# A change to a kernel

A Trainium2 kernel in Tile. Each change is traced through the code before it is run; then its result is given, and at the end why.

## The inputs

The reference program's inputs, by name, type and shape:

~~~text
x: float32 [8, 512, 256]
ctx_1024: float32 [8, 64, 256]
mask_BxSxS2_ik1: int32 [8, 512, 64]
L0_attn_W_q: float32 [256, 256]
L0_attn_W_k: float32 [256, 256]
L0_attn_W_v: float32 [256, 256]
L0_attn_W_o: float32 [256, 256]
L0_attn_W_down_kv: float32 [256, 64]
L0_attn_W_up_k: float32 [64, 256]
L0_attn_W_up_v: float32 [64, 256]
L0_ffn_W_exp: float32 [256, 1024]
L0_ffn_b_exp: float32 [1024]
L0_ffn_up_weights: float32 [10, 512, 2, 2]
L0_ffn_up_bias: float32 [1024]
L0_ffn_down_weights: float32 [10, 512, 2, 2]
L0_ffn_W_con: float32 [1024, 256]
L0_ffn_b_con: float32 [256]
L0_ffn_down_bias: float32 [256]
L1_attn_wq: float32 [1024, 256]
L1_attn_w_kv_down: float32 [128, 256]
L1_attn_w_k_up: float32 [1024, 128]
L1_attn_w_v_up: float32 [1024, 128]
L1_attn_wo: float32 [256, 1024]
L1_xattn_Wq1: float32 [256, 512]
L1_xattn_Wk1: float32 [256, 512]
L1_xattn_Wv1: float32 [256, 512]
L1_xattn_Wk2: float32 [256, 512]
L1_xattn_Wv2: float32 [256, 512]
L1_xattn_Wo: float32 [512, 256]
L1_xattn_bo: float32 [256]
L1_ffn_gamma: float32 [256]
L1_ffn_beta: float32 [256]
L1_ffn_router_w: float32 [8, 256]
L1_ffn_W1: float32 [8, 256, 1024]
L1_ffn_W2: float32 [8, 1024, 256]
~~~

## The kernel

This version passes the check below. Parts that the changes do not touch are left out, as marked.

~~~python
from contextlib import ExitStack, contextmanager
from functools import partial
import numpy as np
import concourse.bass as bass
import concourse.tile as tile
from concourse import mybir
from concourse._compat import with_exitstack
from concourse.masks import make_identity
F32 = mybir.dt.float32
I32 = mybir.dt.int32
AF = mybir.ActivationFunctionType
ALU = mybir.AluOpType
AX = mybir.AxisListType
PSUM = bass.MemoryType.PSUM
P = 128
S = 512
D = 256
S2 = 64
NT = S // P
KC = D // P
NEG = -1.0e30
LN_EPS = 1e-5
PE = mybir.EngineType.PE
ALL = {PE, mybir.EngineType.Activation, mybir.EngineType.DVE, mybir.EngineType.Pool}
SLOT = 2048
TILES = 2
def _pipeline(units, stages, later=None, pieces=1):
    units = list(units)
    stages = [s if isinstance(s, tuple) else (k, s) for k, s in enumerate(stages)]
    for step in range(len(units) + max(k for k, _ in stages)):
        for k, stage in stages:
            if 0 <= step - k < len(units):
                stage(*units[step - k])
        for _ in range(pieces):
            if later:
                later.pop(0)()
    while later:
        later.pop(0)()
@with_exitstack
def decoder_kernel(ctx: ExitStack, tc: tile.TileContext, a: dict, out: bass.AP):
    nc = tc.nc
    NB = a["x"].shape[0]
    NE = a["mo_w1"].shape[0]
    REGION = NB * S
    ETILES = REGION // P
    DOUBLES, SINGLES = 2 * REGION // (TILES * P), NE - 1
    EARLY = 2 * (REGION - S) // (TILES * P) - (NE - 1)
    ROW = D + NE + 1
    pe, act, dve, pool, sp = nc.tensor, nc.scalar, nc.vector, nc.gpsimd, nc.sync
    const = ctx.enter_context(tc.tile_pool(name="const", bufs=1))
    ring = ctx.enter_context(tc.tile_pool(name="ring", bufs=8))
    work = ctx.enter_context(tc.tile_pool(name="work", bufs=2))
    pp = {}
    @contextmanager
    def psum(name, s, t, o):
        pool_of = partial(tc.tile_pool, space=PSUM, reuse_waits="tile")
        with (
            pool_of(name=f"ps_s{name}", bufs=s) as pp["s"],
            pool_of(name=f"ps_t{name}", bufs=t) as pp["t"],
            pool_of(name=f"ps_o{name}", bufs=o) as pp["o"],
        ):
            pp["one"] = o == 1
            yield
    def phase(name):
        return tc.tile_pool(name=name, bufs=2, side="right", reuse_waits="tile")
    def slot(name):
        return ring.tile([P, SLOT], F32, tag="slot", name=name)
    def s_tile(name):
        return pp["s"].tile([P, 2, 512], F32, tag="s", name=name)
    def t_tile(name):
        return pp["t"].tile([P, 4, P], F32, tag="t", name=name)
    def o_tile(name):
        return pp["o"].tile([P, 512], F32, tag="o", name=name)
    def u_tile(name):
        return t_tile(name).rearrange("p i n -> p (i n)") if pp["one"] else o_tile(name)
    n_evac = [0]
    def evac(dst, src):
        n_evac[0] += 1
        if n_evac[0] % 2:
            dve.tensor_copy(dst, src)
        else:
            act.copy(dst, src)
    ident = const.tile([P, P], F32, name="ident")
    make_identity(nc, ident)
    mhalf = const.tile([P, NT], F32, name="mhalf")
    pool.memset(mhalf, -0.5)
    one = const.tile([1, 1], F32, name="one")
    pool.memset(one, 1.0)
    row16 = const.tile([P, 4], F32, name="row16")
# ... lines 90 to 93 left out
    aug = const.tile([P, 1], F32, name="aug")
    dve.tensor_reduce(aug, row16, AX.X, ALU.add)
    noaug = const.tile([P, 1], F32, name="noaug")
    dve.tensor_scalar(noaug, aug, -1.0, 1.0, ALU.mult, ALU.add)
    xs = [const.tile([P, NT, D], F32, name=f"x{b}") for b in range(NB)]
    def load_x(b):
        sp.dma_start(out=xs[b], in_=a["x"][b].rearrange("(i p) d -> p i d", p=P))
    load_x(0)
    def rows(w):
        return w.rearrange("(c p) n -> p c n", p=P)
# ... lines 104 to 113 left out
    wo0 = const.tile([P, KC, D], F32, name="wo0")
# ... lines 115 to 130 left out
    wup = slot("wup").rearrange("p (c n) -> p c n", c=KC)
# ... lines 132 to 134 left out
    upb = const.tile([P, 8], F32, name="upb")
    sp.dma_start(out=upb, in_=a["ff_upb"].rearrange("(c p) -> p c", p=P))
    dnb = const.tile([P, D], F32, name="dnb")
    dnb2 = work.tile([P, D], F32, tag="r", name="dnb2", bufs=1)
# ... lines 139 to 141 left out
    bo1 = const.tile([P, D], F32, name="bo1")
    sp.dma_start(out=bo1, in_=a["xa_bo"].partition_broadcast(P))
    ctxT = const.tile([P, KC, NB * S2], F32, name="ctxT")
    sp.dma_start(out=ctxT, in_=rows(a["ctxT"]))
    small = const.tile([P, 16], F32, name="small")
    sp.dma_start(out=small, in_=a["small"])
    hmask, rev = small[:, 0:8], small[:, 8:16]
    def transposed(dst, src, width=D):
        for c in range(width // P):
            t = t_tile("tT")
            for i in range(NT):
                pe.transpose(t[:, i, :], src[:, i, c * P : (c + 1) * P], ident)
            evac(dst[:, c, :], t.rearrange("p i n -> p (i n)"))
    def x_transposed(b):
        xT = work.tile([P, KC, S], F32, tag="xT", name="xT")
        transposed(xT, xs[b])
        return xT
    def normed(dst, r, on_act=False, then=None):
        st = work.tile([P, NT, 6], F32, tag="st", name="st")
        mv = work.tile([P, NT, 2], F32, tag="mv", name="mv")
        ve = work.tile([P, NT], F32, tag="ve", name="ve")
        rs = work.tile([P, NT], F32, tag="rs", name="rs")
        for i in range(NT):
            dve.bn_stats(st[:, i, :], r[:, i, :])
            dve.bn_aggr(mv[:, i, :], st[:, i, :])
        dve.tensor_scalar(ve, mv[:, :, 1], LN_EPS, None, ALU.add)
        pool.tensor_tensor(rs, ve, mhalf, ALU.pow)
        def scaling(held=lambda instruction: instruction):
            if on_act:
                dve.scalar_tensor_tensor(ve, mv[:, :, 0], -1.0, rs, ALU.mult, ALU.mult)
            for i in range(NT):
                if on_act:
                    held(
                        act.activation(dst[:, i, :], r[:, i, :], AF.Identity, bias=ve[:, i : i + 1], scale=rs[:, i : i + 1])
                    )
                    continue
                dve.tensor_scalar(
                    dst[:, i, :], r[:, i, :], mv[:, i, 0:1], rs[:, i : i + 1], ALU.subtract, ALU.mult
                )
        if then is None:
            scaling()
        else:
            then.append(scaling)
    def r_tile():
        return work.tile([P, NT, D], F32, tag="r", name="r", bufs=1)
    def project_and_norm(b, lhs, w, n, plus, later=None):
        r = r_tile()
        def piece(i2):
# ... lines 190 to 208 left out
    def p_tile(n=S, bufs=3):
        return ph.tile([P, 2, n], F32, tag="p", name="p", bufs=bufs)
    def pt_tile(bufs=2):
        return ph.tile([P, 2, NT, P], F32, tag="pt", name="pt", bufs=bufs)
    def col(name, n):
        return work.tile([P, n], F32, tag=name, name=name, bufs=4)
    def masked_softmax(s, p, m, n, scale, sums, at):
        nm = col("nm", 2)
        for j in range(2):
# ... lines 218 to 232 left out
    def probs_transposed(p, pt, n):
        for j in range(2):
            t = t_tile("tP")
            for k in range(n):
                pe.transpose(t[:, k, :], p[:, j, k * P : (k + 1) * P], ident)
            evac(pt[j], t[:, 0:n, :])
    def butterfly_ops(bfly, bias_row, ahead=4):
        def in_turn(*operands):
            tc.keep_in_program_order(pool.tensor_tensor(*operands))
        def coef(name, k, at, rows_):
            w = bfly.tile([P, 512], F32, tag="coef", name="coef", bufs=ahead + 1)
            sp.dma_start(out=w[0:rows_], in_=a[name][k, at].partition_broadcast(rows_))
            return w
        def stage(name, k, ys, cross):
# ... lines 247 to 249 left out
            for y, rows_, n in ys:
                v = y.rearrange("p c (k two s) -> p c k two s", two=2, s=stride)
                va, vb = [[v[:, c, :, j, :] for c in range(n)] for j in range(2)]
                def temp(name):
                    t = bfly.tile([P, KC, 512], F32, tag=name, name=name, bufs=1)
                    return [t[0:rows_, c].rearrange("p (k s) -> p k s", s=stride) for c in range(n)]
                def scaled_by(dst, src, w, rows_=rows_):
                    in_turn(dst, src, w[0:rows_].rearrange("p (k s) -> p k s", s=stride), ALU.mult)
# ... lines 258 to 264 left out
        def stages():
            row = bias_row.unsqueeze(1)
            for k in range(10):
                yield from stage("ff_upw", k, ((wup, P, KC), (row, 1, 1)), (1, 2))
            for k in reversed(range(10)):
                yield from stage("ff_dnw", k, ((wdnT, P, KC),), (2, 1))
        waiting, coefs, last = [], 0, None
        for fetch, run, mult in stages():
            waiting.append((fetch and fetch(), run, mult))
            coefs += fetch is not None
            while coefs == ahead:
                w, run, mult = waiting.pop(0)
                if w is not None:
                    last, coefs = w, coefs - 1
                run(*([last] if mult else []))
                yield
        for w, run, mult in waiting:
            last = w if w is not None else last
            run(*([last] if mult else []))
            yield
    live = {}
    def qk_tiles():
        q = ph.tile([P, S], F32, tag="q", name="q")
        k = ph.tile([P, S], F32, tag="k", name="k")
        return q, k
    def l0_prepare(b):
        def turn(c):
            if c == 0:
                live["xT", b] = work.tile([P, KC, S], F32, tag="xT", name="xT")
            t = t_tile("tT")
            for i in range(NT):
                pe.transpose(t[:, i, :], xs[b][:, i, c * P : (c + 1) * P], ident)
            act.copy(live["xT", b][:, c, :], t.rearrange("p i n -> p (i n)"))
        def latent():
            xT = live["xT", b]
            latT = work.tile([P, S], F32, tag="lat", name="lat")
            o = t_tile("o_lat").rearrange("p i n -> p (i n)")
            for k in range(KC):
                pe.matmul(o[0:64, :], lhsT=wlat[:, k, :], rhs=xT[:, k, :], start=(k == 0), stop=(k == KC - 1))
            act.copy(latT[0:64, :], o[0:64, :])
            live["lat", b] = latT
# ... lines 306 to 322 left out
    def l0_project(b, g):
        xT, latT = live["xT", b], live["lat", b]
        q, k = qk_tiles()
        s = s_tile("s_qk")
        for c in range(KC):
            pe.matmul(s[:, 0, :], lhsT=wq0[:, c, g * P : (g + 1) * P], rhs=xT[:, c, :], start=(c == 0), stop=(c == KC - 1))
        pe.matmul(s[:, 1, :], lhsT=wupk[:, g * P : (g + 1) * P], rhs=latT[0:64, :], start=True, stop=True)
        act.copy(q, s[:, 0, :])
        act.activation(k, s[:, 1, :], AF.Identity, bias=aug)
        live["qk", b, g] = q, k
        live["mx", b, g] = col("mx", 16).rearrange("p (i j) -> p i j", i=NT)
        live["diag", b, g] = diags[g % 2]
# ... lines 335 to 367 left out
    def l0_shift(b, g):
# ... lines 369 to 377 left out
        made = []
        for name, x, tab in (("kr", k, rise), ("kf", k, fall), ("qf", q, fall), ("qr", q, rise)):
            t = ph.tile([P, S], F32, tag=name, name=name)
# ... lines 381 to 383 left out
    def l0_probs(b, g, kt):
# ... lines 385 to 398 left out
        for s in s2:
            pt = ph.tile([P, 2, S], F32, tag="pt", name="pt", bufs=3)
# ... lines 401 to 403 left out
    def l0_values(b, g, kt):
# ... lines 405 to 417 left out
        if kt == NT - 1:
            oT = ph.tile([P, S], F32, tag="oT", name="oT", bufs=1)
# ... lines 420 to 422 left out
    def l0_finish(b, g):
        if g == 0:
            live["att", b] = work.tile([P, NT, D], F32, tag="att", name="att")
        oT, att = live.pop(("oT", b, g)), live["att", b]
# ... lines 427 to 432 left out
        dve.tensor_tensor(
            att[:, :, g * 64 : (g + 1) * 64].rearrange("p i (h n) -> p i h n", h=4),
            t[:, :, :, 0:16],
            rsum.unsqueeze(3).to_broadcast([P, NT, 4, 16]),
            ALU.mult,
        )
    def l0_output(b):
        made = {}
        def turn(c):
            if c == 0:
                if b == NB - 1:
                    made["aT"] = work.tile([P, KC, S], F32, tag="xT", name="aT")
                else:
                    made["aT"] = ph.tile([P, KC, S], F32, tag="aT", name="aT", bufs=1)
            aT = made["aT"]
            t = t_tile("tT")
            for i in range(NT):
                pe.transpose(t[:, i, :], live["att", b][:, i, c * P : (c + 1) * P], ident)
            act.copy(aT[:, c, :], t.rearrange("p i n -> p (i n)"))
        def product(i2):
            if i2 == 0:
                made["r"] = r_tile()
            aT, r = made["aT"], made["r"]
            o = t_tile("o_out").rearrange("p (j i) n -> p j (i n)", j=2)
            for j in range(2):
                i = 2 * i2 + j
                for c in range(KC):
                    pe.matmul(
                        o[:, j, :], lhsT=aT[:, c, i * P : (i + 1) * P], rhs=wo0[:, c, :], start=(c == 0), stop=(c == KC - 1)
                    )
            dve.tensor_tensor(r[:, 2 * i2 : 2 * i2 + 2, :], o, xs[b][:, 2 * i2 : 2 * i2 + 2, :], ALU.add)
            if i2 == 1:
                normed(xs[b], r, on_act=True, then=None if b == NB - 1 else scalings)
        return [partial(turn, 0), partial(turn, 1), partial(product, 0), partial(product, 1)]
    with tc.tile_pool(name="bfly", bufs=1, side="right") as bfly, phase("l0_self") as ph, psum("a", 3, 1, 1):
        vaug = [ph.tile([P, NT, 288], F32, name=f"vaug{n}", bufs=1) for n in range(2)]
        mneg = ph.tile([P, NT, P], F32, name="mneg", bufs=1)
        pool.memset(mneg, 0.0)
        for n in range(2):
            pool.memset(vaug[n], 1.0)
        scored = slot("scored").rearrange("p (h n) -> p h n", h=4)
        diags = [slot(f"diag{i}").rearrange("p (i h n) -> p i h n", i=NT, h=4) for i in range(2)]
        bias_row = bfly.tile([1, 1024], F32, name="bias_row")
        sp.dma_start(out=bias_row, in_=a["ff_bexp"].rearrange("(o n) -> o n", o=1))
        butterfly = butterfly_ops(bfly, bias_row)
        units = [(b, g) for b in range(NB) for g in range(4)]
        later, scalings = [], []
        with tc.manual_schedule(engines={PE}):
            turn0, turn1, latent, values = l0_prepare(0)
            turn0()
            turn1()
            dve.tensor_tensor(wkT, wkT, wvT, ALU.add)
            o = o_tile("o_wlat")
            for c in range(KC):
                for k in range(KC):
# ... lines 488 to 493 left out
                    )
            act.copy(wlat.rearrange("p c n -> p (c n)"), o[:, 0 : KC * 64])
            latent()
            l0_project(*units[0])
# ... lines 498 to 539 left out
        for piece in later:
            piece()
        for scaling in scalings:
            scaling()
        unfinished = l0_output(NB - 1)
        for _ in butterfly:
            pass
        o = o_tile("o_bias")
        for f in range(8):
            pe.matmul(o[:, f : f + 1], lhsT=bias_row[0:1, f * P : (f + 1) * P], rhs=one, start=True, stop=True)
        dve.tensor_tensor(upb, o[:, 0:8], upb, ALU.add)
    ctx.enter_context(psum("b", 2, 3, 1))
    wqT = slot("wqT").rearrange("p (c n) -> p c n", c=KC)
# ... lines 553 to 559 left out
    def weights_of_layer_1():
        sp.dma_start(out=wqT, in_=rows(a["at_wqT"]))
        sp.dma_start(out=wkdT, in_=rows(a["at_wkdT"]))
        sp.dma_start(out=wkuT, in_=a["at_wkuT"])
        sp.dma_start(out=wvuT, in_=a["at_wvuT"])
        sp.dma_start(out=cs[:, 0, :], in_=a["rope"][0])
        for h in range(0, P, 32):
            sp.dma_start(out=cs[h : h + 32, 1, :], in_=a["rope"][1][h ^ 32 : (h ^ 32) + 32, :])
        sp.dma_start(out=causal, in_=a["causal"])
    def nothing(*_):
        pass
    def turned_x(b):
        xT = work.tile([P, KC, S], F32, tag="xT", name="xT")
        for c in range(KC):
            t = t_tile("tT")
            for i in range(NT):
                pe.transpose(t[:, i, :], xs[b][:, i, c * P : (c + 1) * P], ident)
            act.copy(xT[:, c, :], t.rearrange("p i n -> p (i n)"))
        return xT
    def l0x_keys(b):
        bd = ph.tile([P, KC, 8, S2], F32, tag="bd", name="bd")
        for c in range(KC):
            pool.tensor_tensor(
                bd[:, c],
                ctxT[:, c, b * S2 : (b + 1) * S2].unsqueeze(1).to_broadcast([P, 8, S2]),
                hmask.unsqueeze(2).to_broadcast([P, 8, S2]),
                ALU.mult,
            )
        mi = ph.tile([P, NT, S2], I32, tag="mi", name="mi")
        sp.dma_start(out=mi, in_=a["mask"][b].rearrange("(i p) k -> p i k", p=P))
        bias = ph.tile([P, NT, S2], F32, tag="bias", name="bias")
        dve.tensor_scalar(bias, mi, 1.0, 4.0e9, ALU.subtract, ALU.mult)
        live["bd", b], live["bias", b] = bd, bias
    def l0x_scores(b, i):
        xT, bd, bias = live["xT", b], live["bd", b], live["bias", b]
        if i == 0:
            live["sums", b] = ph.tile([P, NT, 16], F32, tag="sums", name="sums")
        ss = [s_tile("s_xs") for _ in range(2)]
        for c in range(KC):
            for r in range(4):
                quarter = slice(32 * r, 32 * r + 32)
                pe.matmul(
                    ss[r // 2][:, r % 2, c * P : (c + 1) * P],
                    lhsT=xT[quarter, c, i * P : (i + 1) * P],
                    rhs=bd[quarter, c, 2 * r : 2 * r + 2].rearrange("p h k -> p (h k)"),
                    start=True,
                    stop=True,
                )
        p = ph.tile([P, 16, S2], F32, tag="p", name="p")
        mx = col("mx16", 16)
        for j, s in enumerate(ss):
            dve.tensor_tensor(
                p[:, 8 * j : 8 * j + 8].rearrange("p (r h) k -> p r h k", r=2),
                s[:, :, 0 : 2 * P].rearrange("p r (h k) -> p r h k", k=S2),
                bias[:, i, :].unsqueeze(1).unsqueeze(1).to_broadcast([P, 2, 4, S2]),
                ALU.add,
            )
        dve.tensor_reduce(mx, p, AX.X, ALU.max)
        pool.tensor_tensor(p, p, mx.unsqueeze(2).to_broadcast([P, 16, S2]), ALU.subtract)
        live["p", b, i] = p
    def l0x_exps(b, i):
        act.activation(live["p", b, i], live["p", b, i], AF.Exp, scale=0.25)
    def l0x_sums(b, i):
        dve.tensor_reduce(live["sums", b][:, i, :], live["p", b, i], AX.X, ALU.add)
    def l0x_transposes(b, i):
        pf = live.pop(("p", b, i)).rearrange("p h k -> p (h k)")
        if i == 0:
            live["pt", b] = ph.tile([P, 8, S], F32, tag="pt", name="pt", bufs=1)
        pt = live["pt", b]
        for c in range(2):
            t = t_tile("tP")
            for h in range(4):
                pe.transpose(t[:, h, :], pf[:, (4 * c + h) * P : (4 * c + h + 1) * P], ident)
            act.copy(pt[:, 4 * c : 4 * c + 4, i * P : (i + 1) * P], t)
    def l0x_values(b):
        pt = live.pop(("pt", b))
        s = s_tile("s_xpv")
        for c in range(KC):
            for r in range(4):
                pe.matmul(
                    s[32 * r : 32 * r + 32, c, :],
                    lhsT=v2[b % 2][:, 4 * c + r, :],
                    rhs=pt[:, 2 * r + c, :],
                    start=True,
                    stop=True,
                )
        oT = ph.tile([P, KC, S], F32, tag="oT", name="oT", bufs=1)
        for c in range(KC):
            act.copy(oT[:, c, :], s[:, c, :])
        live["oT", b] = oT
        if b + 2 < NB:
            l0x_context(b + 2)
    def l0x_context(b):
        for j in range(2):
            sp.dma_start(
                out=v2[b % 2][64 * j : 64 * (j + 1), :, 16 * j : 16 * (j + 1)],
                in_=a["ctx"][b * S2 : (b + 1) * S2, :].rearrange("k (h two n) -> k h two n", two=2, n=16)[:, :, j, :],
            )
    def l0x_back(b):
        oT, sums = live.pop(("oT", b)), live.pop(("sums", b))
        rsum = ph.tile([P, NT, 16], F32, tag="rsum16", name="rsum16")
        for i in range(NT):
            dve.reciprocal(
                rsum[:, i, :].rearrange("p (c r e) -> p c r e", c=KC, r=4),
                sums[:, i, :].rearrange("p (r c e) -> p c r e", c=KC, r=4),
            )
        rx = ph.tile([P, NT, D], F32, tag="rx", name="rx", bufs=1)
        for i2 in range(2):
            t = t_tile("tO")
            for j in range(2):
                i = 2 * i2 + j
                for c in range(KC):
                    pe.transpose(t[:, 2 * j + c, :], oT[:, c, i * P : (i + 1) * P], ident)
            two = slice(2 * i2, 2 * i2 + 2)
            dve.tensor_tensor(
                rx[:, two, :].rearrange("p i (h n) -> p (i h) n", n=16),
                t.rearrange("p i (h n) -> p (i h) n", n=16),
                rsum[:, two, :].rearrange("p i h -> p (i h)").unsqueeze(2).to_broadcast([P, 32, 16]),
                ALU.mult,
            )
            pool.tensor_tensor(rx[:, two, :], rx[:, two, :], xs[b][:, two, :], ALU.add)
        normed(xs[b], rx, on_act=True, then=backs)
    ups, downs, backs, ends = [], [], [], []
    def ffn(b):
        xT = turned_x(b)
        gs = gates[b % 2]
        made = {}
        xb = work.tile([P, NT, D], F32, tag="att", name="xb")
        pool.tensor_tensor(xb, xs[b], dnb.unsqueeze(1).to_broadcast([P, NT, D]), ALU.add)
        def up(f2):
            s = s_tile("s_h")
            for j in range(2):
                f = 2 * f2 + j
                for c in range(KC):
                    pe.matmul(
                        s[:, j, :],
                        lhsT=wup[:, c, f * P : (f + 1) * P],
                        rhs=xT[:, c, :],
                        start=(c == 0),
                        stop=(c == KC - 1),
                    )
            for j in range(2):
                f = 2 * f2 + j
                act.activation(gs[f], s[:, j, :], AF.Gelu, bias=upb[:, f : f + 1])
        def down(n):
            if n == 0:
                made["r"] = r_tile()
            r = made["r"]
            i, half = n // 2, n % 2
            i2, j = i // 2, i % 2
            if j == 0 and half == 0:
                made["o"] = (t_tile("o_out").rearrange("p i n -> p (i n)") if i2 else o_tile("o_out")).rearrange(
                    "p (i n) -> p i n", i=2
                )
            for f in range(4 * half, 4 * half + 4):
                pe.matmul(
                    made["o"][:, j, :],
                    lhsT=gs[f][:, i * P : (i + 1) * P],
                    rhs=wdn[:, f, :],
                    start=(f == 0),
                    stop=(f == 7),
                )
            if j == 0 or half == 0:
                return
            two = slice(2 * i2, 2 * i2 + 2)
            dve.tensor_tensor(r[:, two, :], made["o"], xb[:, two, :], ALU.add)
            if i2 == 1:
                normed(xs[b], r, on_act=True, then=ends)
        ups.extend(partial(up, f2) for f2 in range(4))
        waiting.append([partial(down, n) for n in range(2 * NT)])
    waiting = []
    with phase("l0_context_ffn") as ph, tc.manual_schedule(engines=ALL):
        v2 = [ph.tile([P, 8, 32], F32, name=f"v2{n}", bufs=1) for n in range(2)]
        for n in range(2):
            pool.memset(v2[n], 0.0)
            l0x_context(n)
        l0x_keys(0)
        live["xT", 0] = turned_x(0)
        more = [slot(f"gate{n}") for n in range(2)]
        few = ph.tile([P, 8, S], F32, name="few", bufs=1)
        gates = [
            [few[:, f, :] for f in range(8)],
            [more[f // 4][:, f % 4 * S : (f % 4 + 1) * S] for f in range(8)],
        ]
        weights_of_layer_1()
        wdn = ph.tile([P, 8, D], F32, tag="wdn", name="wdn", bufs=1)
        def wdn_piece(f):
            t = t_tile("tW")
            for j in range(4):
                pe.transpose(t[:, j, :], wdnT[:, j % 2, (f + j // 2) * P : (f + j // 2 + 1) * P], ident)
            act.copy(wdn[:, f : f + 2, :].rearrange("p f n -> p (f n)"), t.rearrange("p j n -> p (j n)"))
        steps_ = [(b, i) for b in range(NB) for i in range(NT)]
        early = unfinished + [partial(wdn_piece, f) for f in range(0, 8, 2)]
        def one(queue):
            if queue:
                queue.pop(0)()
            elif early:
                early.pop(0)()
        def scale(queue):
            if queue:
                queue.pop(0)()
        for n in range(len(steps_) + 3):
            b, i = n // NT, n % NT
            first = n == NT
            if n < len(steps_):
                l0x_scores(b, i)
            if 0 < n <= len(steps_):
                l0x_sums(*steps_[n - 1])
            if i == 3 and waiting and (len(waiting) > 1 or not ups):
                downs.extend(waiting.pop(0))
            one(downs)
            if 0 < n <= len(steps_):
                l0x_transposes(*steps_[n - 1])
            if i == 1 and b > 1:
                l0x_back(b - 1)
            one(ups)
            if i == 2 and b > 1 or n == NT + 1:
                scale(backs)
            if i == 3:
                scale(ends)
            if n < len(steps_):
                l0x_exps(b, i)
            if i == 0 and b:
                l0x_values(b - 1)
            if first:
                l0x_back(0)
            if i == 2 and b + 1 < NB:
                live["xT", b + 1] = turned_x(b + 1)
            if downs:
                downs.pop(0)()
            if i == 0 and b + 1 < NB:
                l0x_keys(b + 1)
            if i == 2 and b > 1 or n == NT + 1:
                ffn(b - 1)
        while ups or downs or waiting:
            if ups:
                ups.pop(0)()
            if not downs and waiting and (len(waiting) > 1 or not ups):
                downs.extend(waiting.pop(0))
            for _ in range(2):
                if downs:
                    downs.pop(0)()
            scale(ends)
        scale(ends)
    turned = slot("turned").rearrange("p (two j n) -> p two j n", two=2, j=2)
    woT1 = slot("woT1").rearrange("p (c n) -> p c n", c=8)
    sp.dma_start(out=woT1, in_=rows(a["at_woT"]))
    def big_tile(name, bufs=1):
        return ph.tile([P, 8, S], F32, tag="big", name=name, bufs=bufs)
    dram = ctx.enter_context(tc.tile_pool(name="dram", bufs=1, space=bass.MemoryType.DRAM))
    rows_in = dram.tile([NE * REGION, ROW], F32, name="rows_in")
    total = dram.tile([NB * S + P, D], F32, name="total")
    keep = ctx.enter_context(tc.tile_pool(name="routing", bufs=1))
    inumbers = keep.tile([P, NB * NT + NE], I32, name="inumbers")
    numbers = keep.tile([P, NB * NT + NE], F32, name="numbers")
    tokens_at = keep.tile([P, NB * NT + 1], F32, name="tokens_at")
    pool.iota(inumbers[:, 0 : NB * NT + 1], pattern=[[P, NB * NT + 1]], base=0, channel_multiplier=1)
    dve.tensor_copy(tokens_at, inumbers[:, 0 : NB * NT + 1])
    zero = keep.tile([P, ROW], F32, name="zero")
    pool.memset(zero, 0.0)
    dve.tensor_copy(zero[:, D + NE : D + NE + 1], tokens_at[:, NB * NT : NB * NT + 1])
    fills = rows_in.rearrange("(n r p) d -> n p r d", p=P, r=NT)
    for n in range(NE * REGION // (NT * P)):
        sp.dma_start(out=fills[n], in_=zero.unsqueeze(1).to_broadcast([P, NT, ROW]))
    def l1_prepare(b, c):
        cols = slice(c * P, (c + 1) * P)
        def turn():
            live["xT", b] = x_transposed(b)
        def latent():
            xT = live["xT", b]
            latT = work.tile([P, S], F32, tag="lat", name="lat")
            o = u_tile("o_lat")
            for k in range(KC):
                pe.matmul(o, lhsT=wkdT[:, k, :], rhs=xT[:, k, :], start=(k == 0), stop=(k == KC - 1))
            evac(latT, o)
            live["lat", b] = latT
        def q_and_k():
# ... lines 837 to 841 left out
            qk = ph.tile([P, 2, S], F32, tag="qk", name="qk", bufs=3)
# ... lines 843 to 849 left out
        def v():
            latT = live["lat", b]
            t = t_tile("t_v")
            for j in range(NT):
                pe.matmul(t[:, j, :], lhsT=latT[:, j * P : (j + 1) * P], rhs=wvuT[:, cols], start=True, stop=True)
            v = ph.tile([P, NT, P], F32, tag="vc", name="vc", bufs=3)
            act.copy(v, t)
            qk = live.pop(("qk", b, c))
            live["qkv", b, c] = qk[:, 0, :], qk[:, 1, :], v
# ... lines 859 to 861 left out
    GROUPS = ((0, 1), (2,), (3,))
    def scaled(p, sums, n):
        rsum = col("rsum", 4)
        dve.reciprocal(rsum[:, 0:2], sums[:, 0:2])
        for j in range(2):
            dve.tensor_scalar(p[:, j, 0:n], p[:, j, 0:n], rsum[:, j : j + 1], None, ALU.mult)
    put_off = []
    def l1_scores(b, c, m):
        q, k, _ = live["qkv", b, c]
        s = s_tile("s_sc")
        width = sum(i + 1 for i in GROUPS[m]) * P
        p = ph.tile([P, 2, width], F32, tag=f"p{m}", name="p")
        sums = col("sums", 4)
        at = 0
# ... lines 876 to 887 left out
        at = 0
# ... lines 889 to 896 left out
    def l1_blocks(m):
        ats = [sum(j + 1 for j in GROUPS[m] if j < i) for i in GROUPS[m]]
        return [
            [(i, at + k) for i, at in zip(GROUPS[m], ats) if k <= i] for k in range(GROUPS[m][-1] + 1)
        ]
    def l1_transposes(b, c, m):
        p = live.pop(("p", b, c, m))
        pt = pt_tile(bufs=3)
        order = [at for block in l1_blocks(m) for _, at in block]
        for j in range(2):
            t = t_tile("tP")
            for n, at in enumerate(order):
                pe.transpose(t[:, n, :], p[:, j, at * P : (at + 1) * P], ident)
            act.copy(pt[:, j, 0 : len(order), :], t[:, 0 : len(order), :])
        live["pt", b, c, m] = pt
    def out_done(b, c, o, w, n, plus, then=None):
        if c == 0:
            live["aT", b] = big_tile("aT")
        aT = live["aT", b]
        evac(aT[:, c, :], o)
        if c == n - 1:
            project_and_norm(b, aT, w, n, plus(), put_off)
            if then:
                then(b)
    def l1_values(b, c):
        _, _, v = live.pop(("qkv", b, c))
# ... lines 923 to 938 left out
    BEHIND = (1, 2, 0)
# ... lines 940 to 942 left out
        for at in range(len(units) + 1):
# ... lines 944 to 981 left out
    HALF = (S + S2) // 2
# ... lines 983 to 995 left out
    def l1x_context_values(b):
        o = u_tile("o_v2")
        for kc in range(KC):
            pe.matmul(o, lhsT=ctxT[:, kc, b * S2 : (b + 2) * S2], rhs=wv2[:, kc, :], start=(kc == 0), stop=(kc == KC - 1))
        vx = [ph.tile([P, S], F32, tag=f"vx{n}", name="vx") for n in range(2)]
        evac(vx[0], o)
        for n in range(2):
            sp.dma_start(out=vx[1][S2 * n : S2 * (n + 1)], in_=vx[0][S2 * (1 - n) : S2 * (2 - n)])
        live["vx", b], live["vx", b + 1] = vx, vx[::-1]
    def l1x_share(b):
        live["xT", b] = x_transposed(b)
    def l1x_project(b, c, what):
        xT = live["xT", b]
        cols = slice(c * P, (c + 1) * P)
        if what == 0:
            q = ph.tile([P, S], F32, tag="q", name="q")
            live["qk", b, c] = q, ph.tile([P, S + 2 * S2], F32, tag="k", name="k")
# ... lines 1013 to 1034 left out
        v = ph.tile([P, NT, P], F32, tag="vc", name="vc", bufs=3)
        act.copy(v, t)
        live["qkv", b, c] = *live.pop(("qk", b, c)), v
    def l1x_ahead(b, c, i):
        nb, nc_ = (b, c + 1) if c < 3 else (b + 1, 0)
        if i != 1:
            if nb < NB:
                l1x_project(nb, nc_, {0: 0, 2: 1, 3: 2}[i])
        elif b + 1 < NB:
            if c == 1 and b % 2:
                l1x_context_values(b + 1)
            elif c == 2:
                l1x_share(b + 1)
    def l1x_scores(b, c, i):
        q, k, _ = live["qkv", b, c]
# ... lines 1050 to 1067 left out
    def l1x_transposes(b, c, i):
        p = live.pop(("p", b, c, i)).rearrange("p j n -> p (j n)")
        if i == 0:
            live["pt", b, c] = pts[c % 2], ph.tile([P, S], F32, tag="pt2", name="pt2")
# ... lines 1072 to 1080 left out
    def l1x_values(b, c, k):
# ... lines 1082 to 1085 left out
        _, _, v = live["qkv", b, c]
# ... lines 1087 to 1097 left out
        def plus():
            xb = work.tile([P, NT, D], F32, tag="att", name="xb")
            pool.tensor_tensor(xb, xs[b], bo1.unsqueeze(1).to_broadcast([P, NT, D]), ALU.add)
            return xb
        out_done(b, c, o, wo1, 4, plus, routed)
    gb = keep.tile([P, 2, KC], F32, name="gb")
    sp.dma_start(out=gb[:, 0, :], in_=a["mo_gamma"].rearrange("(c p) -> p c", p=P))
    sp.dma_start(out=gb[:, 1, :], in_=a["mo_beta"].rearrange("(c p) -> p c", p=P))
    rw = keep.tile([P, KC, NE], F32, name="rw")
    sp.dma_start(out=rw, in_=rows(a["mo_rwT"]))
    ones = keep.tile([P, P], F32, name="ones")
    under = keep.tile([P, P], F32, name="under")
# ... lines 1110 to 1113 left out
    steps = keep.tile([P, ETILES], F32, name="steps")
    region = keep.tile([P, NE], F32, name="region")
    count = keep.tile([P, NE], F32, name="count")
# ... lines 1117 to 1122 left out
    def e_tile(name):
        return work.tile([P, NT, NE], F32, tag=name, name=name, bufs=1)
    def e_col(name):
        return work.tile([P, NT], F32, tag=name, name=name, bufs=1)
    def over_e(c):
        return c.unsqueeze(2).to_broadcast([P, NT, NE])
    def over_i(c):
        return c.unsqueeze(1).to_broadcast([P, NT, NE])
    def route_norm(b):
        z = keep.tile([P, NT, ROW], F32, tag="zr", name="z")
        normed(z[:, :, 0:D], xs[b])
        dve.tensor_scalar(xs[b], xs[b], 2.0, None, ALU.mult)
        sp.dma_start(out=total[b * S : (b + 1) * S, :].rearrange("(i p) d -> p i d", p=P), in_=xs[b])
        live["z", b] = z
    def route_transposes(b):
        z = live["z", b]
        xnT = work.tile([P, KC, S], F32, tag="xT", name="xnT")
# ... lines 1140 to 1166 left out
        act.activation(pr, pr, AF.Exp, scale=1.0 / 1.5)
# ... lines 1168 to 1171 left out
    def greatest(pick, left):
        top, hit = e_col("top"), e_tile("hit")
        dve.tensor_reduce(top, left, AX.X, ALU.max)
        dve.tensor_tensor(hit, left, over_e(top), ALU.is_equal)
        dve.tensor_tensor(hit, hit, over_i(rev), ALU.mult)
        dve.tensor_reduce(top, hit, AX.X, ALU.max)
        dve.tensor_tensor(pick, over_i(rev), over_e(top), ALU.is_equal)
        return pick
    def route_picks(b):
# ... lines 1181 to 1185 left out
        picked = work.tile([P, NT + 1, NE], F32, tag="both", name="both", bufs=1)
        pool.memset(picked[:, NT, :], 0.0)
        both, z = picked[:, 0:NT, :], live["z", b]
# ... lines 1189 to 1192 left out
    def route_places(b):
        picks, picked = live.pop(("picks", b))
        o = u_tile("o_rank")
        tiles = picked.rearrange("p i e -> p (i e)")
# ... lines 1197 to 1205 left out
        for k in range(2):
            dve.tensor_tensor(hit, picks[k], rank, ALU.mult)
            dve.tensor_reduce(place, hit, AX.X, ALU.add)
            row = work.tile([P, NT], I32, tag=f"irow{k}", name="irow", bufs=2)
# ... lines 1210 to 1217 left out
    tables = ctx.enter_context(tc.tile_pool(name="tables", bufs=1))
    def e_vec(name):
        return tables.tile([P, NE], F32, name=name)
    def passed(dst, c, less, every, op):
        at = steps[:, 0 : ETILES : every]
        n = ETILES // every
        grid = tables.tile([P, NE, ETILES], F32, tag="grid", name="grid")[:, :, 0:n]
        dve.tensor_scalar(dst, c, -float(less), None, ALU.add)
        dve.tensor_tensor(grid, dst.unsqueeze(2).to_broadcast([P, NE, n]), at.unsqueeze(1).to_broadcast([P, NE, n]), op)
        dve.tensor_reduce(dst, grid, AX.X, ALU.add)
    def up_to(dst, n):
        t = tables.tile([P, NE, NE], F32, tag="cum", name="cum")
        dve.tensor_tensor(t, rev.unsqueeze(1).to_broadcast([P, NE, NE]), rev.unsqueeze(2).to_broadcast([P, NE, NE]), ALU.is_ge)
        dve.tensor_tensor(t, t, n.unsqueeze(1).to_broadcast([P, NE, NE]), ALU.mult)
        dve.tensor_reduce(dst, t, AX.X, ALU.add)
    def taken(dst, n, cum, limit):
        dve.tensor_tensor(dst, cum, n, ALU.subtract)
        dve.tensor_scalar(dst, dst, float(limit), None, ALU.min)
        dve.scalar_tensor_tensor(dst, cum, float(limit), dst, ALU.min, ALU.subtract)
    def look_up(e, tile_, mine, n, count_of, cum, first, size):
        spread = [P, n, NE]
        off = tables.tile([P, NE], F32, tag="off", name="off")
# ... lines 1240 to 1244 left out
        past = tables.tile([P, EARLY, NE], F32, tag="past", name="past")[:, 0:n]
# ... lines 1246 to 1254 left out
        none = tables.tile([P, EARLY], F32, tag="none", name="none")[:, 0:n]
        dve.tensor_scalar(none, e, NE - 0.5, float(NE * ETILES - TILES), ALU.is_gt, ALU.mult)
        dve.tensor_tensor(tile_, tile_, none, ALU.max)
    def whole_numbers(tab, name):
        dve.tensor_scalar(tab[:, 0, :], tab[:, 0, :], float(NE - 1), None, ALU.min)
        itab = tables.tile([1, 2, tab.shape[2]], I32, name=name)
        dve.tensor_copy(itab, tab[0:1])
        return itab
    tables_rows = ctx.enter_context(tc.tile_pool(name="rows", bufs=1))
    used = e_vec("used")
    mine1 = tables.tile([P, EARLY, NE], F32, name="mine1")
    LATE = DOUBLES - EARLY
    mine2 = tables.tile([P, LATE + SINGLES + 1, NE], F32, name="mine2")
    where = {}
    def early_blocks():
        full, cum = e_vec("full"), e_vec("cum1")
        passed(full, count, TILES * P, TILES, ALU.is_ge)
        up_to(cum, full)
        tab = tables.tile([P, 2, EARLY], F32, name="tab1")
        look_up(tab[:, 0, :], tab[:, 1, :], mine1, EARLY, full, cum, None, TILES)
        taken(used, full, cum, EARLY)
        itab = whole_numbers(tab, "itab1")
        for n in range(EARLY):
            where[n] = itab[:, :, n], mine1[:, n, :], TILES
    def late_blocks():
        tiles, pairs, cum, more = e_vec("tiles"), e_vec("pairs"), e_vec("cum2"), e_vec("more")
        n = LATE + SINGLES + 1
        tab = tables.tile([P, 2, n], F32, name="tab2")
# ... lines 1283 to 1304 left out
    def moe_load(n, into):
        at, _, size = where[n]
        cells = tables.tile([1, 2], I32, tag="cells", name="cells", bufs=8)
# ... lines 1308 to 1312 left out
        xr = into.tile([P, TILES, ROW], F32, tag="xr", name="xr")[:, 0:size]
# ... lines 1314 to 1317 left out
    def moe_pre(n):
        size = where[n][2]
        xr = live["load", n][0]
        xnT = ph.tile([P, KC, TILES * P], F32, tag="xnT", name="xnT")[:, :, 0 : size * P]
# ... lines 1322 to 1333 left out
    def moe_up(n):
        size = where[n][2]
        _, w1, _, _ = live["load", n]
        xnT = live.pop(("xnT", n))
        h = ph.tile([P, 8, TILES * P], F32, tag="h", name="h").rearrange("p f n -> p (f n)")[:, 0 : 8 * size * P]
# ... lines 1339 to 1341 left out
            s = s_tile("s_h").rearrange("p j (k n) -> p (j k) n", n=size * P)
# ... lines 1343 to 1354 left out
    def moe_down(n):
        _, mine, size = where[n]
        h = live.pop(("h", n))
        xr, _, w2, cells = live.pop(("load", n))
# ... lines 1359 to 1368 left out
        wt = ph.tile([P, TILES, NE], F32, tag="wt", name="wt", bufs=2)[:, 0:size]
        share = ph.tile([P, TILES], F32, tag="share", name="share", bufs=2)[:, 0:size]
        to = ph.tile([P, TILES], I32, tag="to", name="to", bufs=4)[:, 0:size]
# ... lines 1372 to 1376 left out
        y = ph.tile([P, TILES, D], F32, tag="y", name="y", bufs=3)
# ... lines 1378 to 1388 left out
    AHEAD = 1
    def routed(b):
        pieces = [partial(f, b) for f in (route_norm, route_transposes, route_odds, route_picks, route_places)]
        if b == NB - 1:
            last_route.extend(pieces[:1] + 2 * [nothing] + pieces[1:])
            return
        product = put_off.pop()
        put_off.extend([lambda: (product(), pieces[0]()), nothing] + pieces[1:])
        if b == NB - 2:
            put_off.append(early_blocks)
            put_off.extend(partial(moe_load, n, tables_rows) for n in range(AHEAD))
# ... lines 1400 to 1409 left out
    ph = ctx.enter_context(phase("l1_experts"))
    last_route.append(late_blocks)
    xrows = ctx.enter_context(tc.tile_pool(name="xrows", bufs=5, side="right"))
# ... lines 1413 to 1420 left out
    for b in range(NB):
        y = ph.tile([P, NT, D], F32, tag="y_out", name="y_out", bufs=4)
        normed(y, halves[b], on_act=True)
        act.dma_start(out=out[b].rearrange("(p i) d -> p i d", p=P), in_=y)
def _shape_constants():
# ... lines 1426 to 1433 left out
    rope = np.stack([np.tile(cos.T, (2, 1)), np.tile(sin.T, (2, 1))])
# ... lines 1435 to 1441 left out
def _padded_heads(w):
    w = w.reshape(w.shape[0], -1, 16)
    return np.pad(w, ((0, 0), (0, 0), (0, 16))).reshape(w.shape[0], -1)
# ... lines 1445 to 1447 left out
    def maps(w):
        return w.transpose(0, 2, 3, 1).reshape(10, 4, 512)
# ... lines 1450 to 1489 left out
def kernel(**inputs):
# ... lines 1491 to 1494 left out
    for name, v in _arrays(inputs).items():
        arrays[f"in_{name}"] = v
        args[name] = nc.dram_tensor(f"in_{name}", v.shape, mybir.dt.from_np(v.dtype), kind="ExternalInput").ap()
    out = nc.dram_tensor("out_0", arrays["in_x"].shape, F32, kind="ExternalOutput").ap()
# ... lines 1499 to 1503 left out
~~~

## The check

Each version is built for the chip and then run in the instruction-level simulator with its race detector on. The run must end, and the outputs must be finite and agree with the reference within bounds. A version can fail by a data race, a semaphore race, a deadlock, NaN or inf, wrong values, a read of memory that it has not written, or a refusal by the build. The simulator fills memory that was never written with NaN and refuses most reads of bytes that still belong to an earlier tile. Tile gives a tile its slot at its first write; tiles of one tag take their slots in the order in which the code first writes them, while other ready work may be reordered; a deadlock over slots is found when the kernel is built.

## Change 1, to the kernel above

~~~diff
--- before.py
+++ after.py
@@ -462,7 +462,7 @@
                     )
             dve.tensor_tensor(r[:, 2 * i2 : 2 * i2 + 2, :], o, xs[b][:, 2 * i2 : 2 * i2 + 2, :], ALU.add)
             if i2 == 1:
-                normed(xs[b], r, on_act=True, then=None if b == NB - 1 else scalings)
+                normed(xs[b], r, on_act=True, then=ends if b == NB - 1 else scalings)
         return [partial(turn, 0), partial(turn, 1), partial(product, 0), partial(product, 1)]
     with tc.tile_pool(name="bfly", bufs=1, side="right") as bfly, phase("l0_self") as ph, psum("a", 3, 1, 1):
         vaug = [ph.tile([P, NT, 288], F32, name=f"vaug{n}", bufs=1) for n in range(2)]
@@ -605,7 +605,7 @@
                     start=True,
                     stop=True,
                 )
-        p = ph.tile([P, 16, S2], F32, tag="p", name="p")
+        p = ph.tile([P, 16, S2], F32, tag="p", name="p", bufs=4)
         mx = col("mx16", 16)
         for j, s in enumerate(ss):
             dve.tensor_tensor(
@@ -677,34 +677,30 @@
                 rsum[:, two, :].rearrange("p i h -> p (i h)").unsqueeze(2).to_broadcast([P, 32, 16]),
                 ALU.mult,
             )
-            pool.tensor_tensor(rx[:, two, :], rx[:, two, :], xs[b][:, two, :], ALU.add)
+            (pool if b else dve).tensor_tensor(rx[:, two, :], rx[:, two, :], xs[b][:, two, :], ALU.add)
         normed(xs[b], rx, on_act=True, then=backs)
-    ups, downs, backs, ends = [], [], [], []
+    pieces, backs, ends, pluses = [], [], [], []
     def ffn(b):
         xT = turned_x(b)
-        gs = gates[b % 2]
         made = {}
-        xb = work.tile([P, NT, D], F32, tag="att", name="xb")
-        pool.tensor_tensor(xb, xs[b], dnb.unsqueeze(1).to_broadcast([P, NT, D]), ALU.add)
-        def up(f2):
-            s = s_tile("s_h")
-            for j in range(2):
-                f = 2 * f2 + j
-                for c in range(KC):
-                    pe.matmul(
-                        s[:, j, :],
-                        lhsT=wup[:, c, f * P : (f + 1) * P],
-                        rhs=xT[:, c, :],
-                        start=(c == 0),
-                        stop=(c == KC - 1),
-                    )
-            for j in range(2):
-                f = 2 * f2 + j
-                act.activation(gs[f], s[:, j, :], AF.Gelu, bias=upb[:, f : f + 1])
+        def up(f):
+            s = o_tile("s_h") if f % 2 else t_tile("s_h").rearrange("p i n -> p (i n)")
+            for c in range(KC):
+                pe.matmul(
+                    s,
+                    lhsT=wup[:, c, f * P : (f + 1) * P],
+                    rhs=xT[:, c, :],
+                    start=(c == 0),
+                    stop=(c == KC - 1),
+                )
+            act.activation(gates[f], s, AF.Gelu, bias=upb[:, f : f + 1])
+        def plus():
+            made["xb"] = work.tile([P, NT, D], F32, tag="att", name="xb")
+            pool.tensor_tensor(made["xb"], xs[b], dnb.unsqueeze(1).to_broadcast([P, NT, D]), ALU.add)
         def down(n):
             if n == 0:
                 made["r"] = r_tile()
-            r = made["r"]
+            xb, r = made["xb"], made["r"]
             i, half = n // 2, n % 2
             i2, j = i // 2, i % 2
             if j == 0 and half == 0:
@@ -714,7 +710,7 @@
             for f in range(4 * half, 4 * half + 4):
                 pe.matmul(
                     made["o"][:, j, :],
-                    lhsT=gs[f][:, i * P : (i + 1) * P],
+                    lhsT=gates[f][:, i * P : (i + 1) * P],
                     rhs=wdn[:, f, :],
                     start=(f == 0),
                     stop=(f == 7),
@@ -725,9 +721,9 @@
             dve.tensor_tensor(r[:, two, :], made["o"], xb[:, two, :], ALU.add)
             if i2 == 1:
                 normed(xs[b], r, on_act=True, then=ends)
-        ups.extend(partial(up, f2) for f2 in range(4))
-        waiting.append([partial(down, n) for n in range(2 * NT)])
-    waiting = []
+        pluses.append(plus)
+        pieces.extend(partial(up, f) for f in range(8))
+        pieces.extend(partial(down, n) for n in range(2 * NT))
     with phase("l0_context_ffn") as ph, tc.manual_schedule(engines=ALL):
         v2 = [ph.tile([P, 8, 32], F32, name=f"v2{n}", bufs=1) for n in range(2)]
         for n in range(2):
@@ -736,11 +732,7 @@
         l0x_keys(0)
         live["xT", 0] = turned_x(0)
         more = [slot(f"gate{n}") for n in range(2)]
-        few = ph.tile([P, 8, S], F32, name="few", bufs=1)
-        gates = [
-            [few[:, f, :] for f in range(8)],
-            [more[f // 4][:, f % 4 * S : (f % 4 + 1) * S] for f in range(8)],
-        ]
+        gates = [more[f // 4][:, f % 4 * S : (f % 4 + 1) * S] for f in range(8)]
         weights_of_layer_1()
         wdn = ph.tile([P, 8, D], F32, tag="wdn", name="wdn", bufs=1)
         def wdn_piece(f):
@@ -749,58 +741,68 @@
                 pe.transpose(t[:, j, :], wdnT[:, j % 2, (f + j // 2) * P : (f + j // 2 + 1) * P], ident)
             act.copy(wdn[:, f : f + 2, :].rearrange("p f n -> p (f n)"), t.rearrange("p j n -> p (j n)"))
         steps_ = [(b, i) for b in range(NB) for i in range(NT)]
-        early = unfinished + [partial(wdn_piece, f) for f in range(0, 8, 2)]
-        def one(queue):
+        turn0, turn1, product0, product1 = unfinished
+        def some(n):
+            for _ in range(n):
+                if pieces:
+                    pieces.pop(0)()
+        def run(queue):
             if queue:
                 queue.pop(0)()
-            elif early:
-                early.pop(0)()
-        def scale(queue):
-            if queue:
-                queue.pop(0)()
-        for n in range(len(steps_) + 3):
+        for n, aside in enumerate((None, turn0, turn1, product0)):
+            l0x_scores(*steps_[n])
+            if aside is not None:
+                aside()
+            l0x_exps(*steps_[n])
+        for n in range(NT):
+            l0x_sums(*steps_[n])
+            l0x_transposes(*steps_[n])
+        l0x_keys(1)
+        live["xT", 1] = turned_x(1)
+        l0x_values(0)
+        for f in range(0, 8, 2):
+            wdn_piece(f)
+        l0x_scores(*steps_[NT])
+        l0x_back(0)
+        product1()
+        l0x_exps(*steps_[NT])
+        run(backs)
+        ffn(0)
+        run(pluses)
+        for n in range(NT + 1, len(steps_) + 3):
             b, i = n // NT, n % NT
-            first = n == NT
+            early = b == 1 or n == 2 * NT
+            if i == 2 and b > 1:
+                run(backs)
             if n < len(steps_):
                 l0x_scores(b, i)
-            if 0 < n <= len(steps_):
+            if n <= len(steps_):
                 l0x_sums(*steps_[n - 1])
-            if i == 3 and waiting and (len(waiting) > 1 or not ups):
-                downs.extend(waiting.pop(0))
-            one(downs)
-            if 0 < n <= len(steps_):
                 l0x_transposes(*steps_[n - 1])
             if i == 1 and b > 1:
                 l0x_back(b - 1)
-            one(ups)
-            if i == 2 and b > 1 or n == NT + 1:
-                scale(backs)
-            if i == 3:
-                scale(ends)
+            some(2)
+            if i == 0:
+                l0x_values(b - 1)
             if n < len(steps_):
                 l0x_exps(b, i)
-            if i == 0 and b:
-                l0x_values(b - 1)
-            if first:
-                l0x_back(0)
             if i == 2 and b + 1 < NB:
                 live["xT", b + 1] = turned_x(b + 1)
-            if downs:
-                downs.pop(0)()
+            some(1 if early else 2)
+            if i == 1:
+                run(ends)
             if i == 0 and b + 1 < NB:
                 l0x_keys(b + 1)
-            if i == 2 and b > 1 or n == NT + 1:
+            elif i == 1 and b == 1:
+                l0x_keys(b + 1)
+            if i == 3:
+                run(pluses)
+            if i == 2 and b > 1:
                 ffn(b - 1)
-        while ups or downs or waiting:
-            if ups:
-                ups.pop(0)()
-            if not downs and waiting and (len(waiting) > 1 or not ups):
-                downs.extend(waiting.pop(0))
-            for _ in range(2):
-                if downs:
-                    downs.pop(0)()
-            scale(ends)
-        scale(ends)
+        run(pluses)
+        while pieces:
+            run(pieces)
+        run(ends)
     turned = slot("turned").rearrange("p (two j n) -> p two j n", two=2, j=2)
     woT1 = slot("woT1").rearrange("p (c n) -> p c n", c=8)
     sp.dma_start(out=woT1, in_=rows(a["at_woT"]))
~~~

### Trace

1. Hunks in order.
 - `l0_output`: the last batch's scaling goes to `ends`.
 - `l0x_scores`: tag "p" in `ph` gets 4 buffers.
 - `l0x_back(0)`: the residual add runs on `dve`.
 - `ffn`: one `pieces` list of 8 ups and 8 downs. An `up` now takes one bank from "o" or "t" in place of "s". `xb` (tag "att") moves into `plus`, queued in `pluses`.
 - `gates`: one set of eight in two ring slots; `few` is gone.
 - Driver: straight-line opening, then a loop from n = 5. `run(ends)` happens only at `i == 1` and once after the loop.

2. How many batches are there? `rev` is `small[:, 8:16]`, 8 wide, and `over_i(rev)` broadcasts to `[P, NT, NE]`, so NE = 8. `EARLY` = 4(NB - 1) - 7 must be positive, since it is a tile dimension, so NB >= 3. `l1x_context_values(b)` takes columns `b * S2 : (b + 2) * S2` and stores `live["vx", b + 1]`, so batches come in pairs. NB is at least 4. The unguarded `l0x_keys(b + 1)` at b = 1 also needs batch 2. With NB = 4, `steps_` has 16 entries and n runs from 5 to 18.

3. "p": the opening makes p(0,0) to p(0,3), all held before any transpose. Four slots suffice. p(1,0) comes after `l0x_transposes` has popped and read the first four. Growth is 2 x 4 KiB per partition, against 16 KiB freed with `few`.

4. `l0x_back(0)` on DVE: `rx` and `xs[0]` are both SBUF, fp32, full 128 partitions starting in the same quadrant. VectorE may take two SBUF inputs. The same-engine dependency through `rx` gets Tile's wait.

5. "xT" has two slots. Opening: xT0, then aT in `turn0`, then xT1 after the last scores of batch 0, then the ffn(0) copy after `product1` has read aT. At n = 6 `turned_x(2)` is written while xT1 is still needed by `l0x_scores(1,3)` and the ffn copy by up5 to up7. Does this lock? Its first write is `act.copy`. PE has its transposes and up5 ahead of scores(1,3). up5 uses the "o" bank, freed by up3's Gelu, which precedes the blocked copy on ACT. The "s" tiles are freed by DVE adds. PE therefore reaches scores(1,3), releases xT1, and ACT continues. At n = 10 the pair `turned_x(3)` and ffn(1)'s `turned_x(1)` resolves the same way through scores(2,3), which PE meets next.

6. `gates` is shared by successive batches. ffn(0) pieces: 3 at each of n = 5, 6, 7, 8 (`early`), then 4 at n = 9, 16 in all. ffn(1)'s first up is at n = 11, after the last down of batch 0. `wdn` is filled by four `wdn_piece` calls before any down. `xb` is written by `run(pluses)` at n = 11, before ffn(1)'s first down at n = 13.

7. "r" is `work.tile(..., tag="r", bufs=1)`. Who reads each r last? `normed(..., on_act=True, then=ends)` leaves `act.activation(dst[:, i, :], r[:, i, :], ...)` in a deferred `scaling`, so r is held until `run(ends)`.
 - Last batch of `l0_output`: r written by product0 and product1, scaling at n = 5. ffn(0)'s first r write is down(3) at n = 8. Good.
 - ffn(0): down(7) falls in the second `some` of n = 9, and `run(ends)` follows in that same trip. Good.

8. The next batch by hand. ffn(1) is queued at n = 10, after both `some` calls. n = 11: up0-3. n = 12: up4-7. n = 13 (i = 1): down0-3, and `run(ends)` finds an empty list. n = 14: down4-7; down(7) appends ffn(1)'s scaling. ffn(2) is queued. The next trip with i = 1 is n = 17.

9. ffn(2): n = 15: up0-3. n = 16: up4-7. n = 17: the first `some(2)` issues down0 and down1, the second issues down2 and down3. For down(3), i = 1, half = 1, j = 1, so the early return is not taken and `dve.tensor_tensor(r[:, two, :], made["o"], xb[:, two, :], ALU.add)` is the first write of the new r. Only afterwards does this trip reach `run(ends)`, which holds the readers of ffn(1)'s r.

10. Can the engines pass each other, as in step 5? The new r write is on DVE and waits for the one slot, still owed to four ACT activations. Those take `bias=ve[:, i : i + 1]`, and that `ve` is written by `dve.scalar_tensor_tensor(ve, ...)`, the first line of the same `scaling`. It is a DVE instruction that stands after the new r write. `tc.manual_schedule(engines=ALL)` includes DVE, so it is not moved ahead. The cycle is: DVE r write, slot release by ACT, `ve` from DVE, behind the r write. Unlike step 5, the needed producer is on the blocked engine itself. In the old driver `scale(ends)` ran at i = 3 and in the drain loop.

11. Could `backs` drain it? No: `run(backs)` pops a different list. A larger NB leaves n = 17 the same, since `early` is false there too.

12. The remaining places. "ve", "rs" and "mv" have two slots: `l0x_back(2)`'s are consumed at n = 14 before ffn(1)'s are made, and `l0x_back(3)` at n = 17 takes the second. `bd(2)` at n = 5 follows batch 0's scores; `bd(3)` at n = 8 follows scores(1,3). The "o" bank is held by down0-3 with no up between. After the loop, ffn(2)'s scaling is queued at n = 18, while ffn(3)'s down(3) again writes r before the single closing `run(ends)`. That would repeat the cycle, and if it did not, one scaling would never run and `xs[3]` would lack its normalisation.

13. Weighing: the r cycle is fixed by program order on DVE and one slot, so it is met on every schedule, and while the kernel is built. The skipped last scaling would give wrong values but lies behind it. The forecast is a deadlock over the "r" slot at n = 17.

Verdict before the run: it deadlocks (chance of passing: 3 in 100).

### Result

The version deadlocked.

~~~text
DeadlockException: Deadlock detected!
Tile both_20262 (needed by I-20263, InstMemset from kernel.py::1189) is waiting for a slot of tag 'both' (without tag= or offset=, a tile's tag is its name) of pool 'work' (bufs=1); all of that tag's slots are held by both_19433.
Tile r_8104 (needed by I-8123, InstTensorTensor from kernel.py::721) is waiting for a slot of tag 'r' (without tag= or offset=, a tile's tag is its name) of pool 'work' (bufs=1); all of that tag's slots are held by r_7811.
Tile tT_8174 (needed by I-8175, InstMatmult from kernel.py::576) is waiting for a slot of tag 't' of pool 'ps_tb' (bufs=3); all of that tag's slots are held by o_out_8163, tP_8151, tP_8157.
If the tiles on a line above must be live at the same time, raise bufs= for their tag or give some of them another tag.
  line 1501, in kernel: with tile.TileContext(nc) as tc:
~~~

## Trying a fix

Steps 8 to 10 found it: `r_8104`, first written by `I-8123` at line 721, is down(3) of ffn(2); `r_7811` is ffn(1)'s. Step 12's drain repeats the cycle. This repair empties `ends` before each next r write, so both places get a pop.

~~~diff
--- before.py
+++ after.py
@@ -790,5 +790,5 @@
                 live["xT", b + 1] = turned_x(b + 1)
             some(1 if early else 2)
-            if i == 1:
+            if i in (1, 3):
                 run(ends)
             if i == 0 and b + 1 < NB:
@@ -803,4 +803,5 @@
         while pieces:
             run(pieces)
+            run(ends)
         run(ends)
     turned = slot("turned").rearrange("p (two j n) -> p two j n", two=2, j=2)
~~~

The scaling queued at i = 2 now runs at i = 3, two trips before the next down(3). The drain pops ffn(NB - 2)'s scaling after its first up and the last one after down(7). The transposes between the r write and `tT_8174` imply at least six batches, but the order repeats every four trips. The `t` and `both` lines look like consequences. The remaining risk is a separate fault in the new driver that the deadlock hid. Chance of passing: 88 in 100.

The patched version passed the check.

The run confirms that the two added calls together remove the deadlock and that no second fault fails the check. It tested neither call alone and did not run on a chip. The patch cures the fault and keeps the whole change. It gives up only the later place of the scaling: its four activations now stand in ACT's order before the next batch's later Gelus. By the same trip count, issuing `run(ends)` ahead of the first `some(2)` at `i == 1` would also serve in the loop.

## Why change 1 failed

The deciding rule is that a one-slot tag is freed only when all the old tile's accessors have finished, so with DVE kept in order nothing those accessors need may stand on DVE behind the new tile's first write. It comes from the stated Tile behaviour, `tc.manual_schedule(engines=ALL)` and the message. Before the change, `scale(ends)` at `i == 3` and in every turn of the drain loop protected these lines.

On a chip. The build stops while the instructions are being ordered, so no program exists and nothing reaches a chip.

The trace in hindsight. Steps 8 to 10 decided it, and they hold.

Step 2's "With NB = 4" was a guess. The message refutes it: tT_8174 follows o_out_8163 by the eight matmuls of down(4) and down(5), the exp and the new xT, so it belongs to `turned_x(b + 1)` with b = 4, hence NB >= 6. Step 12 inherits the guess: "while ffn(3)'s down(3) again writes r" is placed after the loop, but that down comes at n = 21, inside it. The pair at the end is NB - 2 and NB - 1, and the batch left unscaled would be NB - 1.

That fault at the end was never run on its own. It is real in structure, and the patched version lacks it, since its drain calls `run(ends)` after every piece. Step 11 correctly keeps n = 17 for larger NB.

To carry over. When a driver is rewritten around deferred readers of a tile in a one-slot tag, list for each batch the trip of the next tile's first write and the trip of the deferred call, in the steady loop and in the final drain. Where the call comes later, check whether any of the old tile's readers, or anything that they need, stands behind that write on the engine that it blocks, or behind something on another engine that waits for the write. If so, issue the call before the write.
